# A change to a kernel

A Trainium2 kernel in Tile. Each change is traced through the code before it is run; then its result is given, and at the end why.

## The kernel

This version passes the check below.

~~~python
from contextlib import ExitStack
import concourse.bass as bass
import concourse.tile as tile
from concourse import mybir
from concourse.masks import make_identity
from concourse._compat import with_exitstack
F32 = mybir.dt.float32
BF16 = mybir.dt.bfloat16
AF = mybir.ActivationFunctionType
ALU = mybir.AluOpType
AX = mybir.AxisListType
P = 128
T = 512
NST = 16
NTAP = 4
RANK = 8
GROUP = 16
HEAD = 64
@with_exitstack
def kernel_body(
    ctx: ExitStack,
    tc: tile.TileContext,
    x: bass.AP,
    norm_g: bass.AP,
    norm_b: bass.AP,
    in_w: bass.AP,
    conv_w: bass.AP,
    conv_b: bass.AP,
    xp_w: bass.AP,
    dt_w: bass.AP,
    dt_b: bass.AP,
    a_log: bass.AP,
    d_par: bass.AP,
    op_w: bass.AP,
    proj_w: bass.AP,
    proj_b: bass.AP,
    skip: bass.AP,
    wqk: bass.AP,
    wv: bass.AP,
    b_qkv: bass.AP,
    w_out: bass.AP,
    b_out: bass.AP,
    out: bass.AP,
):
    nc = tc.nc
    B, C, L = x.shape
    NC = C // P
    NT = L // T
    DI = conv_b.shape[0]
    NH = DI // P
    SUB = T // P
    LANE = 32
    CUT = T - T // 4
    BLK = 32
    KS = P // BLK
    NQ = NST // KS
    NJ = P // BLK
    const = ctx.enter_context(tc.tile_pool(name="const", bufs=1))
    small = ctx.enter_context(tc.tile_pool(name="small", bufs=2))
    wk = ctx.enter_context(tc.tile_pool(name="wk", bufs=2))
    LEAD = 2
    dram = ctx.enter_context(tc.tile_pool(name="dram", bufs=2, space=bass.MemoryType.DRAM))
    ps_y = ctx.enter_context(tc.tile_pool(name="ps_y", bufs=1, space=bass.MemoryType.PSUM))
    ps_c = ctx.enter_context(tc.tile_pool(name="ps_c", bufs=1, space=bass.MemoryType.PSUM))
    ps_d = ctx.enter_context(tc.tile_pool(name="ps_d", bufs=LEAD, space=bass.MemoryType.PSUM))
    ps_w = ctx.enter_context(tc.tile_pool(name="ps_w", bufs=4, space=bass.MemoryType.PSUM))
    held, now, due = [0], [None], []
    def work_bank(name, behind=1):
        held[0] += behind
        return ps_w.tile([P, T], F32, tag="w", name=name)
    def free(n=1):
        held[0] -= n
    def later(n, what):
        done = []
        def both():
            what()
            done.append(True)
        if now[0] is None:
            both()
        else:
            due.append((now[0] + n, both))
        return done
    def until(*done):
        while not all(done):
            yield "wait"
    def pause(n):
        return until(later(n, lambda: None))
    def room(when="wait"):
        while now[0] is not None and held[0] >= limit[0]:
            yield when
    limit, norming = [0], []
    def cols(v, b):
        return v[b].rearrange("(c p) l -> p c l", p=P)
    def mm(out_, lhsT, rhs, abreast=1, **how):
        work["mm"] += (0.25 if rhs.dtype == BF16 else 1.0) * rhs.shape[-1] / T / abreast
        nc.tensor.matmul(out_, lhsT, rhs, **how)
    work = {"mm": 0.0}
    def no_tile(spare=0):
        return now[0] is not None and held_x[0] + spare >= TILES
    def new_tile(name):
        held_x[0] += 1
        return wk.tile([P, NC, T], F32, tag="x", name=name, bufs=TILES)
    def load_now(src, name):
        xt = new_tile(name)
        nc.sync.dma_start(xt, src)
        return xt
    def load(src, name):
        while no_tile():
            yield "wait"
        return load_now(src, name)
    TILES = 3
    held_x = [0]
    def free_x():
        held_x[0] -= 1
    def load_x(b, t, why):
        return load(cols(x, b)[:, :, t * T : (t + 1) * T], f"x{why}_{b}_{t}")
    ident = const.tile([P, P], F32, tag="ident", name="ident")
    make_identity(nc, ident)
    ones = const.tile([P, LANE], F32, tag="ones", name="ones")
    nc.vector.memset(ones, 1.0)
    mean = const.tile([P, 1], F32, tag="mean", name="mean")
    nc.vector.memset(mean, 0.0)
    for i in range(NC):
        nc.vector.memset(mean[i * LANE : i * LANE + 1, :], 1.0 / C)
    grp = const.tile([P, P // GROUP, GROUP], F32, tag="grp", name="grp")
    nc.gpsimd.memset(grp, 1.0 / GROUP)
    nc.gpsimd.affine_select(
        out=grp, in_=grp, compare_op=ALU.is_ge, fill=0.0, base=0,
        pattern=[[-GROUP, P // GROUP], [0, GROUP]], channel_multiplier=1,
    )
    nc.gpsimd.affine_select(
        out=grp, in_=grp, compare_op=ALU.is_ge, fill=0.0, base=GROUP - 1,
        pattern=[[GROUP, P // GROUP], [0, GROUP]], channel_multiplier=-1,
    )
    grp = grp.rearrange("p g i -> p (g i)")
    sel = const.tile([P, NQ, KS, BLK], BF16, tag="sel", name="sel")
    nc.vector.memset(sel, 0.0)
    for i in range(1, 4):
        r = slice(i * LANE, (i + 1) * LANE)
        nc.vector.tensor_copy(
            sel[r].rearrange("p q k i -> p (q k) i"),
            ident[r, i * LANE : i * LANE + NST].unsqueeze(2).to_broadcast([LANE, NST, BLK]),
        )
    sel = sel.rearrange("p q k i -> p q (k i)")
    minus = const.tile([P, P], BF16, tag="minus", name="minus")
    nc.vector.memset(minus, 0.0)
    nc.vector.tensor_scalar(minus[2 * LANE :, :], ident[2 * LANE :, :], -1.0, None, ALU.mult)
    fold = const.tile([P, BLK], F32, tag="fold", name="fold")
    for k in range(KS):
        r = slice(k * BLK, (k + 1) * BLK)
        nc.vector.tensor_copy(fold[r, :], ident[r, r])
    eps = const.tile([P, 1], F32, tag="eps", name="eps")
    nc.vector.memset(eps, 1e-5)
    mhalf = const.tile([P, NC], F32, tag="mhalf", name="mhalf")
    nc.vector.memset(mhalf, -0.5)
    def column(v, n, name):
        t = const.tile([P, n], F32, tag=name, name=name)
        nc.scalar.dma_start(t, v.rearrange("(c p) -> p c", p=P))
        return t
    def rows(v, t, queue=nc.scalar):
        queue.dma_start(t, v.rearrange("(c p) f -> p c f", p=P))
        return t
    def const_rows(v, name):
        return rows(v, const.tile([P, v.shape[0] // P, v.shape[1]], F32, tag=name, name=name))
    w_cv = const.tile([P, NTAP, DI], F32, tag="w_cv", name="w_cv")
    w_x = wk.tile([P, DI], F32, tag="bx", name="w_x", bufs=3)
    nc.scalar.dma_start(w_x, in_w[:, 0:DI])
    conv_bc = wk.tile([P, NTAP, DI], F32, tag="h", name="conv_bc", bufs=2)
    nc.scalar.dma_start(conv_bc, conv_w.partition_broadcast(P))
    nc.vector.tensor_tensor(w_cv, conv_bc, w_x.unsqueeze(1).to_broadcast([P, NTAP, DI]), ALU.mult)
    w_z = const.tile([P, DI], F32, tag="w_z", name="w_z")
    nc.scalar.dma_start(w_z, in_w[:, DI : 2 * DI])
    cb = column(conv_b, NH, "cb")
    w_xp = const.tile([P, NH, P], F32, tag="w_xp", name="w_xp")
    nc.vector.memset(w_xp, 0.0)
    for i in range(1, 4):
        nc.scalar.dma_start(
            w_xp[:, :, i * LANE : i * LANE + NST],
            xp_w[:, RANK + NST : RANK + 2 * NST].rearrange("(c p) f -> p c f", p=P),
        )
    nc.scalar.dma_start(
        w_xp[:, :, 0 : RANK + NST],
        xp_w[:, 0 : RANK + NST].rearrange("(c p) f -> p c f", p=P),
    )
    nc.scalar.dma_start(
        w_xp[:, :, LANE + NST : LANE + NST + RANK], xp_w[:, 0:RANK].rearrange("(c p) f -> p c f", p=P)
    )
    w_dt = const.tile([NH * LANE, P], F32, tag="w_dt", name="w_dt")
    nc.vector.memset(w_dt, 0.0)
    for e in range(NH):
        r = e * (LANE + NST)
        nc.scalar.dma_start(w_dt[r : r + RANK, :], dt_w[:, e * P : (e + 1) * P])
    dtb = column(dt_b, NH, "dtb")
    dpar = column(d_par, NH, "dpar")
    dg = const.tile([P, NH, P], F32, tag="dg", name="dg")
    for e in range(NH):
        nc.vector.tensor_scalar(dg[:, e, :], ident, dpar[:, e : e + 1], None, ALU.mult)
    g_sb = column(norm_g, NC, "g_sb")
    b_sb = column(norm_b, NC, "b_sb")
    skd = ident
    a_sb = rows(a_log, wk.tile([P, NH, NST], F32, tag="sq", name="a_sb", bufs=4))
    w_op = const_rows(op_w, "w_op")
    sk = const.tile([P, 1], F32, tag="sk", name="sk")
    nc.scalar.dma_start(sk, skip.partition_broadcast(P))
    w_pr = const_rows(proj_w, "w_pr")
    pb = column(proj_b, NC, "pb")
    w_qk = const_rows(wqk, "w_qk")
    bqk = const.tile([P, 2 * C], BF16, tag="bqk", name="bqk")
    b_all = wk.tile([P, 2 * C], F32, tag="bx", name="b_all", bufs=3)
    nc.scalar.dma_start(b_all, b_qkv[0 : 2 * C].partition_broadcast(P))
    bv = column(b_qkv[2 * C : 3 * C], NC, "bv")
    bo = column(b_out, NC, "bo")
    nc.vector.tensor_copy(bqk, b_all)
    for i in (2, 3):
        r = slice(i * LANE, P)
        nc.vector.tensor_tensor(b_all[r, :], b_all[r, :], bqk[r, :], ALU.subtract)
        nc.vector.tensor_copy(bqk[r, :], b_all[r, :])
    a_k = wk.tile([P, NH, KS, NQ], F32, tag="sq", name="a_k", bufs=4)
    nc.scalar.activation(a_k, a_sb.rearrange("p e (q k) -> p e k q", k=KS), AF.Exp)
    nc.vector.tensor_scalar(a_k, a_k, -1.0, None, ALU.mult)
    a_t = const.tile([P, NH, NJ, NQ], F32, tag="a_t", name="a_t")
    for k in range(KS):
        for j in range(NJ):
            nc.sync.dma_start(
                a_t[k * BLK : (k + 1) * BLK, :, j, :], a_k[j * BLK : (j + 1) * BLK, :, k, :]
            )
    nc.vector.tensor_scalar(skd, ident, sk, None, ALU.mult)
    for o in range(NC):
        pw = work_bank(f"pw_{o}")
        for c in range(NC):
            mm(
                pw[:, 0:1], w_pr[:, c, o * P : (o + 1) * P], b_sb[:, c : c + 1],
                start=(c == 0), stop=(c == NC - 1),
            )
        nc.vector.tensor_tensor(pb[:, o : o + 1], pb[:, o : o + 1], pw[:, 0:1], ALU.add)
    for c in range(NC):
        nc.vector.tensor_scalar(w_pr[:, c, :], w_pr[:, c, :], g_sb[:, c : c + 1], None, ALU.mult)
    def stats_tile(name):
        return small.tile([P, NC, NT, 6], F32, tag="stats", name=name)
    def stats_end(stats, name):
        mv = small.tile([P, NC, 2], F32, tag="mv", name=f"mv_{name}")
        for c in range(NC):
            nc.vector.bn_aggr(mv[:, c, :], stats[:, c, :, :].rearrange("p t s -> p (t s)"))
        cm = small.tile([P, NC], F32, tag="cm", name=f"cm_{name}")
        nc.vector.tensor_copy(cm, mv[:, :, 0])
        pm = work_bank(f"pm_{name}")
        mm(pm[:, 0:NC], grp, cm, start=True, stop=True)
        gm = small.tile([P, NC], F32, tag="gm", name=f"gm_{name}")
        nc.vector.tensor_copy(gm, pm[:, 0:NC])
        dev = small.tile([P, NC], F32, tag="dev", name=f"dev_{name}")
        nc.vector.tensor_tensor(dev, cm, gm, ALU.subtract)
        nc.vector.tensor_tensor(dev, dev, dev, ALU.mult)
        nc.vector.tensor_tensor(dev, dev, mv[:, :, 1], ALU.add)
        pv = work_bank(f"pv_{name}")
        mm(pv[:, 0:NC], grp, dev, start=True, stop=True)
        gr = small.tile([P, NC], F32, tag="gr", name=f"gr_{name}", bufs=4)
        nc.vector.tensor_scalar(gr, pv[:, 0:NC], 1e-5, None, ALU.add)
        free(2)
        nc.gpsimd.tensor_tensor(gr, gr, mhalf, ALU.pow)
        off = small.tile([P, NC], F32, tag="off", name=f"off_{name}", bufs=4)
        ngm = small.tile([P, NC], F32, tag="ngm", name=f"ngm_{name}", bufs=4)
        nc.vector.tensor_scalar(ngm, gm, -1.0, None, ALU.mult)
        nc.vector.tensor_tensor(off, ngm, gr, ALU.mult)
        return gr, off, ngm
    def group_norm(dst, xt, norm):
        gr, off, _ = norm
        for c in range(NC):
            nc.scalar.activation(
                dst[:, c, :], xt[:, c, :], AF.Identity,
                bias=off[:, c : c + 1], scale=gr[:, c : c + 1],
            )
            if c == 1:
                yield "free"
        yield
    def bc(v, n):
        return v.unsqueeze(1).to_broadcast([P, n, v.shape[-1]])
    def layer_norm(v, name, gained):
        def means(parts, what, when):
            yield from room()
            sums = work_bank(f"{what}_sums_{name}")
            for c in range(NC):
                mm(
                    sums[c * LANE : (c + 1) * LANE, :], ones, parts[c],
                    start=True, stop=True, abreast=NC,
                )
            got = wk.tile([P, T], F32, tag="sq", name=f"{what}_got_{name}", bufs=4)
            def take():
                nc.scalar.copy(got, sums)
                free()
            copied = later(2, take)
            yield
            yield from until(copied)
            yield when
            yield from room(when)
            bank = work_bank(f"{what}_{name}")
            mm(bank, mean.to_broadcast([P, P]), got, start=True, stop=True)
            return bank
        while norming:
            yield "wait"
        norming.append(name)
        mu = yield from means([v[:, c, :] for c in range(NC)], "mu", "one ahead")
        yield "wide"
        nc.vector.tensor_tensor(v, v, bc(mu, NC), ALU.subtract)
        free()
        yield "free"
        sqs = []
        for c in range(NC):
            sqs.append(wk.tile([P, T], F32, tag="sq", name=f"sq_{name}_{c}", bufs=4))
            nc.scalar.activation(sqs[c], v[:, c, :], AF.Square)
            if c == 1:
                yield "free"
        var = yield from means(sqs, "var", "two ahead")
        rs = wk.tile([P, T], F32, tag="sq", name=f"rs_{name}", bufs=4)
        def root():
            nc.scalar.activation(rs, var, AF.Ln, bias=eps)
            nc.scalar.activation(var, rs, AF.Exp, scale=-0.5)
        rooted = later(2, root)
        yield
        yield from until(rooted)
        yield "wide"
        nc.vector.tensor_tensor(v, v, bc(var, NC), ALU.mult)
        free()
        norming.clear()
        yield
        if gained:
            for c in range(NC):
                nc.scalar.activation(
                    v[:, c, :], v[:, c, :], AF.Identity,
                    bias=b_sb[:, c : c + 1], scale=g_sb[:, c : c + 1],
                )
                if c % 2:
                    yield "free"
    def normed(xn, pad, prev_pad, b, t, norm):
        body = xn[:, :, NTAP - 1 : NTAP - 1 + T]
        nc.sync.dma_start(body, cols(x, b)[:, :, t * T : (t + 1) * T])
        yield "free"
        if prev_pad is None:
            nc.gpsimd.memset(xn[:, :, 0 : NTAP - 1], 0.0)
        else:
            nc.gpsimd.tensor_copy(xn[:, :, 0 : NTAP - 1], prev_pad)
        yield from group_norm(body, body, norm)
        yield from layer_norm(body, f"a_{b}_{t}", True)
        nc.gpsimd.tensor_copy(pad, xn[:, :, T : T + NTAP - 1])
    def projected(ym, stats, x1, b, t):
        nm = f"{b}_{t}"
        yield from layer_norm(ym, f"b_{nm}", False)
        while no_tile():
            yield "wait"
        xt = new_tile(f"xr_{nm}")
        taken = []
        def take(o, pp):
            nc.scalar.activation(xt[:, o, :], pp, AF.Identity, bias=pb[:, o : o + 1])
            free()
        for o in range(NC):
            yield from room()
            pp = work_bank(f"pp_{nm}_{o}")
            for c in range(NC):
                mm(
                    pp, w_pr[:, c, o * P : (o + 1) * P], ym[:, c, :],
                    start=(c == 0), stop=(c == NC - 1),
                )
                if c == 1:
                    yield "more"
            taken.append(later(2, lambda o=o, pp=pp: take(o, pp)))
            yield
        yield from until(*taken)
        nc.gpsimd.dma_start(xt, cols(x, b)[:, :, t * T : (t + 1) * T], accum_op=ALU.add)
        yield from pause(4)
        for o in range(NC):
            nc.vector.bn_stats(stats[:, o, t, :], xt[:, o, :])
            if o % 2:
                yield
        nc.sync.dma_start(x1, xt)
        later(2, free_x)
    def inputs(f, xn, c, nm):
        xz = f["xz"] = wk.tile([P, 2, NH, T], F32, tag="xz", name=f"xz_{nm}", bufs=3)
        pc = [None] * NH
        def taps(e, ks):
            for k in ks:
                mm(
                    pc[e], w_cv[:, k, e * P : (e + 1) * P], xn[:, c, k : k + T],
                    start=(k == 0), stop=(k == NTAP - 1),
                )
        def take(e):
            nc.scalar.activation(xz[:, 0, e, :], pc[e], AF.Identity, bias=cb[:, e : e + 1])
        for e in range(NH):
            pc[e] = work_bank(f"pc_{nm}_{e}", 0)
            taps(e, range(NTAP // 2))
            yield
            taps(e, range(NTAP // 2, NTAP))
            later(2, lambda e=e: take(e))
            yield
        for e in range(NH):
            pz = work_bank(f"pz_{nm}_{e}", 0)
            mm(
                pz, w_z[:, e * P : (e + 1) * P], xn[:, c, NTAP - 1 : NTAP - 1 + T],
                start=True, stop=True,
            )
            later(2, lambda e=e, pz=pz: nc.scalar.copy(xz[:, 1, e, :], pz))
            yield
    def time_banks(f, nm):
        f["pt"] = [work_bank(f"pt_{nm}_{e}", 0) for e in range(NH)]
        for e in range(NH):
            r = slice(e * LANE, (e + 1) * LANE)
            mm(f["pt"][e], w_dt[r, :], f["dtr"][r, :], start=True, stop=True, abreast=NH)
    def time_steps(f, nm):
        for e in range(NH):
            nc.scalar.activation(
                f["both"][:, 0, e, :], f["pt"][e], AF.Softplus, bias=dtb[:, e : e + 1]
            )
    def to_rows(f, v, nm):
        if v:
            nc.gpsimd.tensor_tensor(f["both"][:, 1], f["both"][:, 0], f["xz"][:, 0], ALU.mult)
        d_rows = dram.tile([P, NH, T], F32, tag=f"d_rows{v}", name=f"d_rows{v}_{nm}")
        nc.sync.dma_start(d_rows, f["both"][:, v])
        f["d_rows", v] = d_rows
    def spread(f, e, nm):
        d = wk.tile([P, 2, NJ, T], F32, tag="d_all", name=f"d_all_{nm}_{e}")
        for v in range(2):
            src = f["d_rows", v].rearrange("(j i) e t -> i e j t", i=BLK)[:, e]
            for k in range(KS):
                nc.sync.dma_start(d[k * BLK : (k + 1) * BLK, v], src)
        f["d_all", e] = d
    def mixers(f, nm):
        pd = work_bank(f"pd_{nm}", 0)
        for e in range(NH):
            mm(pd, w_xp[:, e, :], f["xz"][:, 0, e, :], start=(e == 0), stop=(e == NH - 1))
        yield
        f["both"] = wk.tile([P, 2, NH, T], F32, tag="dt", name=f"dt_{nm}", bufs=1)
        dtr = f["dtr"] = f["both"][0 : 2 * LANE, 1, NH - 1, :]
        nc.scalar.copy(dtr, pd[0 : 2 * LANE, :])
        b_rows = f["b_rows"] = dram.tile([NST, T], F32, tag="b_rows", name=f"b_rows_{nm}", bufs=3)
        nc.sync.dma_start(b_rows, dtr[RANK : RANK + NST, :])
        c_rows = f["c_rows"] = dram.tile(
            [NST, T - CUT], F32, tag="c_rows", name=f"c_rows_{nm}", bufs=3
        )
        nc.sync.dma_start(c_rows, dtr[LANE : LANE + NST, CUT:])
        parts = f["parts"] = wk.tile([P, CUT], BF16, tag="parts", name=f"parts_{nm}", bufs=3)
        nc.scalar.copy(parts, pd[:, :CUT])
        for i in (2, 3):
            yield
            mm(pd[:, :CUT], minus, parts, start=False, stop=True, skip_group_check=True)
            yield
            nc.scalar.copy(parts[i * LANE :, :], pd[i * LANE :, :CUT])
    JJ = NJ // 2
    SLOTS = NH * NQ * JJ
    AWAY = (2, 10)
    BEHIND = [s + 1 for s in AWAY]
    def place(g):
        n, r = divmod(g, SLOTS)
        e, r = divmod(r, NQ * JJ)
        return n, e, *divmod(r, JJ)
    b_all, c_all, c_sb, dAs, bxs, hs, ys = {}, {}, {}, {}, {}, {}, {}
    def for_states(dst, rows_, q):
        for k in range(KS):
            nc.sync.dma_start(
                dst[k * BLK : (k + 1) * BLK, :], rows_[q * KS + k, :].partition_broadcast(BLK)
            )
    def b_row(g):
        n, e, q, _ = place(g)
        b_all[g // JJ] = wk.tile([P, T], F32, tag="b_all", name=f"b_all_{g}", bufs=3)
        for_states(b_all[g // JJ], fs[n]["b_rows"], q)
    def c_tail(g):
        n, e, q, _ = place(g)
        c_sb[g // JJ] = wk.tile([P, T - CUT], F32, tag="c_sb", name=f"c_sb_{g}", bufs=2)
        for_states(c_sb[g // JJ], fs[n]["c_rows"], q)
    def c_row(g):
        n, e, q, _ = place(g)
        got = ps_c.tile([P, CUT], F32, tag="c", name=f"c_all_{g}")
        mm(got, sel[:, q, :], fs[n]["parts"], start=True, stop=True)
        c_all[g // JJ] = got
    def decay(k):
        n, e, q, jj = place(k // 2)
        j = jj * 2 + k % 2
        dAs[k] = ps_d.tile([P, T], F32, tag="dA", name=f"dA_{k}")
        nc.scalar.activation(
            dAs[k], fs[n]["d_all", e][:, 0, j, :], AF.Exp, scale=a_t[:, e, j, q : q + 1]
        )
    def drive(g):
        n, e, q, jj = place(g)
        bxs[g] = wk.tile([P, 2, T], F32, tag="bx", name=f"bx_{g}", bufs=3)
        nc.gpsimd.tensor_tensor(
            bxs[g], fs[n]["d_all", e][:, 1, jj * 2 : jj * 2 + 2, :], bc(b_all[g // JJ], 2), ALU.mult
        )
    def slot(g, last, after):
        n, e, q, jj = place(g)
        b, t, c = steps[n]
        if g + 2 < last:
            drive(g + 2)
        if jj == 0:
            if g + 3 * JJ < last:
                b_row(g + 3 * JJ)
            hs[g // JJ] = wk.tile([P, NJ, T], F32, tag="h", name=f"h_{g}", bufs=2)
        elif g + 1 < last:
            c_tail(g + 1)
        h = hs[g // JJ]
        for i in range(2):
            j = jj * 2 + i
            nc.vector.tensor_tensor_scan(
                h[:, j, :], dAs.pop(2 * g + i), bxs[g][:, i, :],
                0.0 if t == 0 else st[:, c, e, q, j : j + 1], ALU.mult, ALU.add,
            )
            if 2 * g + i + LEAD < 2 * last:
                decay(2 * g + i + LEAD)
            if i == 0 and g and (g - 1) % SLOTS not in BEHIND:
                product(g - 1, last)
        del bxs[g]
        if jj == JJ - 1:
            nc.gpsimd.tensor_copy(st[:, c, e, q, :], h[:, :, T - 1])
            nc.gpsimd.tensor_tensor(
                h[:, :, CUT:], h[:, :, CUT:], bc(c_sb.pop(g // JJ), NJ), ALU.mult
            )
        if g % SLOTS in BEHIND:
            product(g, last)
        after()
    def product(g, last):
        _, _, _, jj = place(g)
        own = hs[g // JJ][:, jj * 2 : jj * 2 + 2, :CUT]
        nc.vector.tensor_tensor(own, own, bc(c_all[g // JJ], 2), ALU.mult)
        if jj == JJ - 1:
            if g + 1 < last:
                c_row(g + 1)
            fold_states(g)
    def fold_states(g):
        n, e, q, _ = place(g)
        if q == 0:
            ys[n, e] = ps_y.tile([P, T], F32, tag="y", name=f"y_{n}_{e}")
            mm(ys[n, e], dg[:, e, :], fs[n]["xz"][:, 0, e, :], start=True, stop=False)
        h = hs.pop(g // JJ)
        for j in range(NJ):
            mm(
                ys[n, e][j * BLK : (j + 1) * BLK, :], fold, h[:, j, :],
                start=False, stop=(q == NQ - 1), abreast=NJ,
            )
    def take_y(f, n, e):
        nc.scalar.copy(f["xz"][:, 0, e, :], ys.pop((n, e)))
    def gate(f, e):
        nc.gpsimd.tensor_tensor(
            f["xz"][:, 1, e, :], f["xz"][:, 1, e, :], f["xz"][:, 0, e, :], ALU.mult
        )
    def out_proj(f, xn, c, nm):
        po = f["po"] = work_bank(f"po_{nm}", 0)
        mm(po, skd, xn[:, c, NTAP - 1 : NTAP - 1 + T], start=True, stop=False)
        for e in range(NH):
            mm(po, w_op[:, e, :], f["xz"][:, 1, e, :], start=False, stop=(e == NH - 1))
    def with_skip(f, xn, c):
        nc.scalar.copy(xn[:, c, NTAP - 1 : NTAP - 1 + T], f["po"])
    def stats0(stats, b):
        for t in range(NT):
            xt = yield from load_x(b, t, "s")
            yield
            for c in range(NC):
                nc.vector.bn_stats(stats[:, c, t, :], xt[:, c, :])
                if c == NC - 1:
                    later(1, free_x)
                if c % 2:
                    yield "wait" if c == NC - 1 else None
    def attention(b, x1s, stats):
        both = wk.tile([P, NC, C], F32, tag="m3", name=f"kq_{b}", bufs=1)
        kq = both[:, 0, 0 : C // 2].rearrange("p (c d) -> p c d", c=NC)
        tiles = {}
        def fetch(t, why, spare=1):
            if t < NT and t not in tiles and not no_tile(spare):
                x1 = load_now(x1s[t], f"x{why}_{b}_{t}")
                tiles[t] = x1, pause(2)
        def fetched(t, why):
            fetch(t, why)
            while t not in tiles:
                yield "wait"
                fetch(t, why, 0)
            x1, landing = tiles.pop(t)
            yield from landing
            return x1
        qk, ready = {}, {}
        def relu(i, pq):
            nc.scalar.activation(qk[i], pq, AF.Relu)
            free()
        def add(pk, first):
            if first:
                nc.vector.tensor_copy(kq, pk)
            else:
                nc.vector.tensor_tensor(kq, pk, kq, ALU.add)
            free()
        def sums(v):
            yield from until(ready.pop(2 * v), ready.pop(2 * v + 1))
            yield from room()
            q, k = qk.pop(2 * v), qk.pop(2 * v + 1)
            pk = work_bank(f"pk_{b}_{v}")[:, 0 : C // 2].rearrange("p (c d) -> p c d", c=NC)
            for p in range(NC):
                for i in range(P // HEAD):
                    r = slice(p * P + i * HEAD, p * P + (i + 1) * HEAD)
                    mm(
                        pk[i * HEAD : (i + 1) * HEAD, p, :], q[:, r], k[:, r],
                        start=(p == 0), stop=(p == NC - 1), skip_group_check=True,
                    )
            return later(2, lambda: add(pk, v == 0))
        fetch(0, "a")
        yield
        norm = stats_end(stats, f"b{b}")
        yield
        for v in range(NT * SUB):
            t, u = divmod(v, SUB)
            if u == 0:
                gn = yield from fetched(t, "a")
                yield "free"
                yield from group_norm(gn, gn, norm)
            for j in range(2):
                yield from room()
                i = 2 * v + j
                pq = work_bank(f"pq_{b}_{i}")
                mm(
                    pq, sel[:, 0, 0:1].to_broadcast([P, P]), bqk[:, j * C : (j + 1) * C],
                    start=True, stop=False,
                )
                for c in range(NC):
                    mm(
                        pq, gn[:, c, u * P : (u + 1) * P], w_qk[:, c, j * C : (j + 1) * C],
                        start=False, stop=(c == NC - 1),
                    )
                    if c == 1:
                        yield "more"
                qk[i] = both[:, 1 + i % 3, :]
                ready[i] = later(2, lambda i=i, pq=pq: relu(i, pq))
                if u:
                    fetch(t + 1, "a")
                if (u, j) == (SUB - 1, 1):
                    later(1, free_x)
                yield
                if v and j == 0:
                    yield from sums(v - 1)
                    yield
        added = yield from sums(NT * SUB - 1)
        yield
        yield from until(added)
        m2 = yield from load(w_out.rearrange("(c p) f -> p c f", p=P), f"w_o_{b}")
        w_v = yield from load(wv.rearrange("(c p) f -> p c f", p=P), f"w_v_{b}")
        kqn = wk.tile([P, NC, P], F32, tag="res", name=f"kqn_{b}", bufs=1)
        nc.gpsimd.memset(kqn, 0.0)
        nrm = small.tile([P, NC], F32, tag="nrm", name=f"nrm_{b}")
        nc.vector.tensor_reduce(nrm, kq, AX.X, ALU.add)
        nc.vector.tensor_scalar(nrm, nrm, 1e-6, None, ALU.add)
        nc.vector.reciprocal(nrm, nrm)
        for i in range(P // HEAD):
            r = slice(i * HEAD, (i + 1) * HEAD)
            nc.vector.tensor_tensor(
                kqn[r, :, r], kq[r, :, :],
                nrm[r, :].unsqueeze(2).to_broadcast([HEAD, NC, HEAD]), ALU.mult,
            )
        yield
        taken = []
        def take2(p, pm):
            nc.scalar.copy(m2[:, p, :], pm)
            free()
        for p in range(NC):
            yield from room()
            pm = work_bank(f"pm2_{b}_{p}")
            mm(pm, kqn[:, p, :], m2[:, p, :], start=True, stop=True)
            taken.append(later(2, lambda p=p, pm=pm: take2(p, pm)))
            yield
        yield from until(*taken)
        gr, _, ngm = norm
        m3 = wk.tile([P, NC, C], F32, tag="m3", name=f"m3_{b}", bufs=1)
        taken = []
        def take3(m, pm):
            nc.scalar.activation(m3[:, m, :], pm, AF.Copy, scale=gr[:, m : m + 1])
            free()
        for m in range(NC):
            yield from room()
            pm = work_bank(f"pm3_{b}_{m}")
            for p in range(NC):
                mm(
                    pm, w_v[:, p, m * P : (m + 1) * P], m2[:, p, :],
                    start=(p == 0), stop=(p == NC - 1),
                )
                if p == 1:
                    yield "more"
            taken.append(later(2, lambda m=m, pm=pm: take3(m, pm)))
            yield
        yield from until(*taken)
        fetch(0, "b")
        ob = small.tile([P, NC], F32, tag="ob", name=f"ob_{b}")
        taken = []
        def offset(o, pm):
            nc.vector.tensor_tensor(ob[:, o : o + 1], pm[:, 0:1], bo[:, o : o + 1], ALU.add)
            free()
        for o in range(NC):
            yield from room()
            pm = work_bank(f"pob_{b}_{o}")
            for p in range(NC):
                mm(
                    pm[:, 0:1], m2[:, p, o * P : (o + 1) * P], bv[:, p : p + 1],
                    start=(p == 0), stop=False,
                )
            for m in range(NC):
                mm(
                    pm[:, 0:1], m3[:, m, o * P : (o + 1) * P], ngm[:, m : m + 1],
                    start=False, stop=(m == NC - 1),
                )
            taken.append(later(2, lambda o=o, pm=pm: offset(o, pm)))
            yield
        yield from until(*taken)
        free_x()
        free_x()
        for o in range(NC):
            for k in range(P // BLK):
                r = slice(k * BLK, (k + 1) * BLK)
                v = m3[r, o, o * P + k * BLK : o * P + (k + 1) * BLK]
                nc.vector.tensor_tensor(v, v, fold[r, :], ALU.add)
        def store(t, o, pp):
            res = wk.tile([P, T], F32, tag="res", name=f"res_{b}_{t}_{o}", bufs=1)
            nc.scalar.activation(res, pp, AF.Identity, bias=ob[:, o : o + 1])
            nc.sync.dma_start(cols(out, b)[:, o, t * T : (t + 1) * T], res)
            free()
        for t in range(NT):
            x1 = yield from fetched(t, "b")
            for o in range(NC):
                yield from room()
                pp = work_bank(f"pr_{b}_{t}_{o}")
                for m in range(NC):
                    mm(
                        pp, m3[:, m, o * P : (o + 1) * P], x1[:, m, :],
                        start=(m == 0), stop=(m == NC - 1),
                    )
                    if m == 1:
                        yield "more"
                later(2, lambda t=t, o=o, pp=pp: store(t, o, pp))
                fetch(t + 1, "b")
                if o == NC - 1:
                    later(1, free_x)
                yield
    steps = [(b, t, c) for b in range(B) for t in range(NT) for c in range(NC)]
    N = len(steps)
    names = [f"{b}_{t}_{c}" for b, t, c in steps]
    fs = [{} for _ in steps]
    xn, pads = {}, {}
    norms, stats1, x1s = {}, {}, {}
    st = const.tile([P, NC, NH, NQ, NJ], F32, tag="st", name="st")
    def run(pieces):
        for _ in pieces:
            pass
    def input_norm(b):
        stats = stats_tile(f"st0_{b}")
        yield from stats0(stats, b)
        norms[b] = stats_end(stats, f"a{b}")
        yield
    def tile_norm(b, t):
        xn[b, t] = wk.tile([P, NC, NTAP - 1 + T], F32, tag="xn", name=f"xn_{b}_{t}", bufs=3)
        pads[b, t] = small.tile([P, NC, NTAP - 1], F32, tag="pad", name=f"pad_{b}_{t}")
        yield from normed(
            xn[b, t], pads[b, t], pads[b, t - 1] if t else None, b, t, norms[b]
        )
    def leave(b, t):
        if t == 0:
            stats1[b] = stats_tile(f"st1_{b}")
            x1s[b] = [
                dram.tile([P, NC, T], F32, tag="x1", name=f"x1_{b}_{i}", bufs=3 * NT)
                for i in range(NT)
            ]
        ym = xn[b, t][:, :, NTAP - 1 : NTAP - 1 + T]
        yield from projected(ym, stats1[b], x1s[b][t], b, t)
        if t == NT - 1:
            add_to(rest, attention(b, x1s[b], stats1[b]))
    def step_inputs(n):
        b, t, c = steps[n]
        return inputs(fs[n], xn[b, t], c, names[n])
    def silu(n):
        nc.scalar.activation(fs[n]["xz"], fs[n]["xz"], AF.Silu)
    ahead, late, rest, light = [], [], [], []
    def add_to(queue, pieces):
        queue.append([pieces, None])
    ANYWHERE = ("wide", "one ahead", "two ahead")
    def one(queue, may=ANYWHERE):
        while queue:
            if queue[0][1] not in (None, "wait", "more", "free") and queue[0][1] not in may:
                return False
            queue[0][1] = next(queue[0][0], queue)
            if queue[0][1] is not queue:
                return queue[0][1] != "wait"
            queue.pop(0)
        return False
    run(input_norm(0))
    run(tile_norm(0, 0))
    run(step_inputs(0))
    silu(0)
    run(mixers(fs[0], names[0]))
    b_row(0)
    c_tail(0)
    time_banks(fs[0], names[0])
    time_steps(fs[0], names[0])
    for v in range(2):
        to_rows(fs[0], v, names[0])
    spread(fs[0], 0, names[0])
    for g in range(JJ, 3 * JJ, JJ):
        b_row(g)
    c_row(0)
    for g in range(2):
        drive(g)
    run(step_inputs(1))
    silu(1)
    run(mixers(fs[1], names[1]))
    nc.scalar.preload_act_table_set("natural_log_exp_and_others")
    for k in range(LEAD):
        decay(k)
    with tc.manual_schedule():
        credit, seen, mix, held[0], held_x[0] = 0.0, work["mm"], iter(()), 0, 0
        for n, (b, t, c) in enumerate(steps):
            f, nm = fs[n], names[n]
            before = fs[n - 1] if n else None
            nxt = fs[n + 1] if n + 1 < N else None
            front = step_inputs(n + 2) if n + 2 < N else iter(())
            last_mix, mix = mix, mixers(fs[n + 2], names[n + 2]) if n + 2 < N else iter(())
            if c == 0 and (t + 1 < NT or b + 1 < B):
                add_to(ahead, tile_norm(b, t + 1) if t + 1 < NT else tile_norm(b + 1, 0))
            if c == 0 and t == 0 and b + 1 < B:
                add_to(light, input_norm(b + 1))
            assert c != 2 or not ahead
            for s in range(SLOTS):
                def after():
                    nonlocal credit, seen
                    now[0] = n * SLOTS + s
                    for what in [w for at, w in due if at <= now[0]]:
                        what()
                    due[:] = [d for d in due if d[0] > now[0]]
                    if s == 0 and before is not None:
                        take_y(before, n - 1, 1)
                    if s == SLOTS // 2:
                        take_y(f, n, 0)
                    if s < 1:
                        next(last_mix, None)
                    if s == 1:
                        spread(f, 1, nm)
                        if before is not None:
                            gate(before, 1)
                        if nxt is not None:
                            time_banks(nxt, names[n + 1])
                    if s == 2 and nxt is not None:
                        nc.scalar.preload_act_table_set("softplus")
                        time_steps(nxt, names[n + 1])
                        nc.scalar.preload_act_table_set("natural_log_exp_and_others")
                    if s == 5 and before is not None:
                        pb_, pt_, pc_ = steps[n - 1]
                        with_skip(before, xn[pb_, pt_], pc_)
                        if pc_ == NC - 1:
                            add_to(late, leave(pb_, pt_))
                    if s in (2, 4, 5, 6, 7, 8):
                        next(front, None)
                    if s == 3 and nxt is not None:
                        to_rows(nxt, 0, names[n + 1])
                        to_rows(nxt, 1, names[n + 1])
                    if s == 3 and before is not None:
                        pb_, pt_, pc_ = steps[n - 1]
                        out_proj(before, xn[pb_, pt_], pc_, names[n - 1])
                    if s == 9:
                        gate(f, 0)
                        if nxt is not None:
                            spread(nxt, 0, names[n + 1])
                    if s == 10 and n + 2 < N:
                        silu(n + 2)
                        nc.scalar.preload_act_table_set("natural_log_exp_and_others")
                    if s >= 11:
                        next(mix, None)
                    may = [
                        what for k, what in ((0, "wide"), (1, "one ahead"), (2, "two ahead"))
                        if any(a - 2 * k <= s <= a - k for a in AWAY) or (k == 2 and s >= SLOTS - 2)
                    ]
                    if light and light[0][1] == "wait" or s in AWAY and not any(
                        q and q[0][1] == "wide" for q in (ahead, late)
                    ):
                        one(light)
                    limit[0] = 3 if 9 <= s < 13 else 2
                    credit = min(credit + 3.5 - (work["mm"] - seen), 2.6)
                    busy = False
                    for queue in (ahead, late, rest):
                        kind = queue[0][1] if queue else None
                        if queue is ahead or kind == "free" or credit > 0 or kind == "more" and not busy:
                            start = work["mm"]
                            one(queue, ANYWHERE if queue is ahead and (c, s) > (1, 4) else may)
                            credit -= work["mm"] - start
                            busy = busy or work["mm"] - start > 1
                    seen = work["mm"]
                slot(n * SLOTS + s, N * SLOTS, after)
            fs[n - 1].clear() if n else None
        product(N * SLOTS - 1, N * SLOTS)
        now[0] = None
        for _, what in due:
            what()
    take_y(fs[N - 1], N - 1, 1)
    gate(fs[N - 1], 1)
    out_proj(fs[N - 1], xn[B - 1, NT - 1], NC - 1, names[N - 1])
    with_skip(fs[N - 1], xn[B - 1, NT - 1], NC - 1)
    add_to(late, leave(B - 1, NT - 1))
    while late or rest:
        one(late) or one(rest)
def kernel(**inputs):
    import numpy as _np
    import concourse.bacc as _bacc
    import concourse.tile as _tile
    from concourse import mybir as _mybir
    from concourse.bass_utils import run_bass_kernel_spmd as _run
    a = {k: _np.asarray(v) for k, v in inputs.items()}
    x = a["x"]
    n_b, n_c, hh, ww = x.shape
    l0 = {k[8:]: v for k, v in a.items() if k.startswith("L0_conv_")}
    l1 = {k[8:]: v for k, v in a.items() if k.startswith("L1_conv_")}
    heads = n_c // HEAD
    laid = {
        "x": x.reshape(n_b, n_c, hh * ww),
        "norm_g": l0["norm_g"],
        "norm_b": l0["norm_b"],
        "in_w": l0["in_proj_w"].T,
        "conv_w": l0["conv_w"].T,
        "conv_b": l0["conv_b"],
        "xp_w": l0["x_proj_w"].T,
        "dt_w": l0["dt_proj_w"].T,
        "dt_b": l0["dt_proj_b"],
        "a_log": l0["A_log"],
        "d_par": l0["D_param"],
        "op_w": l0["out_proj_w"].T,
        "proj_w": l0["proj_w"].T,
        "proj_b": l0["proj_b"],
        "skip": l0["skip_scale"],
        "wqk": l1["w_qkv"][: 2 * n_c].T,
        "wv": l1["w_qkv"][2 * n_c :],
        "b_qkv": l1["b_qkv"],
        "w_out": l1["w_out"].reshape(n_c, HEAD, heads).transpose(2, 1, 0).reshape(n_c, n_c),
        "b_out": l1["b_out"],
    }
    nc = _bacc.Bacc("TRN2", target_bir_lowering=False, num_devices=1)
    arrays, args = {}, []
    for name, v in laid.items():
        v = _np.ascontiguousarray(v)
        arrays[f"in_{name}_dram"] = v
        args.append(
            nc.dram_tensor(f"in_{name}_dram", v.shape, _mybir.dt.from_np(v.dtype), kind="ExternalInput").ap()
        )
    args.append(
        nc.dram_tensor("out_0_dram", (n_b, n_c, hh * ww), _mybir.dt.from_np(_np.dtype("float32")), kind="ExternalOutput").ap()
    )
    with _tile.TileContext(nc) as tc:
        kernel_body(tc, *args)
    r = _run(nc, [arrays], core_ids=[0])
    return r.results[0]["out_0_dram"].reshape(n_b, n_c, hh, ww)
~~~

## The check

Each version is built for the chip and then run in the instruction-level simulator with its race detector on. The run must end, and the outputs must be finite and agree with the reference within bounds. A version can fail by a data race, a semaphore race, a deadlock, NaN or inf, wrong values, a read of memory that it has not written, or a refusal by the build. The simulator fills memory that was never written with NaN and refuses most reads of bytes that still belong to an earlier tile. Tile gives a tile its slot at its first write; tiles of one tag take their slots in the order in which the code first writes them, while other ready work may be reordered; a deadlock over slots is found when the kernel is built.

## Change 1, to the kernel above

~~~diff
--- before.py
+++ after.py
@@ -58,12 +58,12 @@
     const = ctx.enter_context(tc.tile_pool(name="const", bufs=1))
     small = ctx.enter_context(tc.tile_pool(name="small", bufs=2))
     wk = ctx.enter_context(tc.tile_pool(name="wk", bufs=2))
-    LEAD = 2
+    LEAD = 3
     dram = ctx.enter_context(tc.tile_pool(name="dram", bufs=2, space=bass.MemoryType.DRAM))
     ps_y = ctx.enter_context(tc.tile_pool(name="ps_y", bufs=1, space=bass.MemoryType.PSUM))
     ps_c = ctx.enter_context(tc.tile_pool(name="ps_c", bufs=1, space=bass.MemoryType.PSUM))
     ps_d = ctx.enter_context(tc.tile_pool(name="ps_d", bufs=LEAD, space=bass.MemoryType.PSUM))
-    ps_w = ctx.enter_context(tc.tile_pool(name="ps_w", bufs=4, space=bass.MemoryType.PSUM))
+    ps_w = ctx.enter_context(tc.tile_pool(name="ps_w", bufs=3, space=bass.MemoryType.PSUM))
     held, now, due = [0], [None], []
     def work_bank(name, behind=1):
         held[0] += behind
@@ -287,7 +287,7 @@
             def take():
                 nc.scalar.copy(got, sums)
                 free()
-            copied = later(2, take)
+            copied = later(1, take)
             yield
             yield from until(copied)
             yield when
@@ -314,7 +314,7 @@
         def root():
             nc.scalar.activation(rs, var, AF.Ln, bias=eps)
             nc.scalar.activation(var, rs, AF.Exp, scale=-0.5)
-        rooted = later(2, root)
+        rooted = later(1, root)
         yield
         yield from until(rooted)
         yield "wide"
@@ -361,7 +361,7 @@
                 )
                 if c == 1:
                     yield "more"
-            taken.append(later(2, lambda o=o, pp=pp: take(o, pp)))
+            taken.append(later(1, lambda o=o, pp=pp: take(o, pp)))
             yield
         yield from until(*taken)
         nc.gpsimd.dma_start(xt, cols(x, b)[:, :, t * T : (t + 1) * T], accum_op=ALU.add)
@@ -388,7 +388,7 @@
             taps(e, range(NTAP // 2))
             yield
             taps(e, range(NTAP // 2, NTAP))
-            later(2, lambda e=e: take(e))
+            later(1, lambda e=e: take(e))
             yield
         for e in range(NH):
             pz = work_bank(f"pz_{nm}_{e}", 0)
@@ -396,7 +396,7 @@
                 pz, w_z[:, e * P : (e + 1) * P], xn[:, c, NTAP - 1 : NTAP - 1 + T],
                 start=True, stop=True,
             )
-            later(2, lambda e=e, pz=pz: nc.scalar.copy(xz[:, 1, e, :], pz))
+            later(1, lambda e=e, pz=pz: nc.scalar.copy(xz[:, 1, e, :], pz))
             yield
     def time_banks(f, nm):
         f["pt"] = [work_bank(f"pt_{nm}_{e}", 0) for e in range(NH)]
@@ -593,7 +593,7 @@
                         pk[i * HEAD : (i + 1) * HEAD, p, :], q[:, r], k[:, r],
                         start=(p == 0), stop=(p == NC - 1), skip_group_check=True,
                     )
-            return later(2, lambda: add(pk, v == 0))
+            return later(1, lambda: add(pk, v == 0))
         fetch(0, "a")
         yield
         norm = stats_end(stats, f"b{b}")
@@ -620,7 +620,7 @@
                     if c == 1:
                         yield "more"
                 qk[i] = both[:, 1 + i % 3, :]
-                ready[i] = later(2, lambda i=i, pq=pq: relu(i, pq))
+                ready[i] = later(1, lambda i=i, pq=pq: relu(i, pq))
                 if u:
                     fetch(t + 1, "a")
                 if (u, j) == (SUB - 1, 1):
@@ -655,7 +655,7 @@
             yield from room()
             pm = work_bank(f"pm2_{b}_{p}")
             mm(pm, kqn[:, p, :], m2[:, p, :], start=True, stop=True)
-            taken.append(later(2, lambda p=p, pm=pm: take2(p, pm)))
+            taken.append(later(1, lambda p=p, pm=pm: take2(p, pm)))
             yield
         yield from until(*taken)
         gr, _, ngm = norm
@@ -674,7 +674,7 @@
                 )
                 if p == 1:
                     yield "more"
-            taken.append(later(2, lambda m=m, pm=pm: take3(m, pm)))
+            taken.append(later(1, lambda m=m, pm=pm: take3(m, pm)))
             yield
         yield from until(*taken)
         fetch(0, "b")
@@ -696,7 +696,7 @@
                     pm[:, 0:1], m3[:, m, o * P : (o + 1) * P], ngm[:, m : m + 1],
                     start=False, stop=(m == NC - 1),
                 )
-            taken.append(later(2, lambda o=o, pm=pm: offset(o, pm)))
+            taken.append(later(1, lambda o=o, pm=pm: offset(o, pm)))
             yield
         yield from until(*taken)
         free_x()
@@ -723,7 +723,7 @@
                     )
                     if m == 1:
                         yield "more"
-                later(2, lambda t=t, o=o, pp=pp: store(t, o, pp))
+                later(1, lambda t=t, o=o, pp=pp: store(t, o, pp))
                 fetch(t + 1, "b")
                 if o == NC - 1:
                     later(1, free_x)
@@ -825,7 +825,7 @@
                         take_y(before, n - 1, 1)
                     if s == SLOTS // 2:
                         take_y(f, n, 0)
-                    if s < 1:
+                    if s < 2:
                         next(last_mix, None)
                     if s == 1:
                         spread(f, 1, nm)
@@ -837,7 +837,7 @@
                         nc.scalar.preload_act_table_set("softplus")
                         time_steps(nxt, names[n + 1])
                         nc.scalar.preload_act_table_set("natural_log_exp_and_others")
-                    if s == 5 and before is not None:
+                    if s == 4 and before is not None:
                         pb_, pt_, pc_ = steps[n - 1]
                         with_skip(before, xn[pb_, pt_], pc_)
                         if pc_ == NC - 1:
@@ -857,7 +857,7 @@
                     if s == 10 and n + 2 < N:
                         silu(n + 2)
                         nc.scalar.preload_act_table_set("natural_log_exp_and_others")
-                    if s >= 11:
+                    if s >= 12:
                         next(mix, None)
                     may = [
                         what for k, what in ((0, "wide"), (1, "one ahead"), (2, "two ahead"))
@@ -867,8 +867,8 @@
                         q and q[0][1] == "wide" for q in (ahead, late)
                     ):
                         one(light)
-                    limit[0] = 3 if 9 <= s < 13 else 2
-                    credit = min(credit + 3.5 - (work["mm"] - seen), 2.6)
+                    limit[0] = 1 if s in (SLOTS - 1, 0, 1, 2) else 2
+                    credit = min(credit + 4.0 - (work["mm"] - seen), 2.6)
                     busy = False
                     for queue in (ahead, late, rest):
                         kind = queue[0][1] if queue else None
@@ -879,6 +879,7 @@
                             busy = busy or work["mm"] - start > 1
                     seen = work["mm"]
                 slot(n * SLOTS + s, N * SLOTS, after)
+                print("DBG", n, s, held[0], held_x[0], [q[0][1] if q else None for q in (ahead, late, rest)], len(rest), round(credit,2))
             fs[n - 1].clear() if n else None
         product(N * SLOTS - 1, N * SLOTS)
         now[0] = None
~~~

### Trace

1. The hunks in order.
 - `LEAD` 2→3, which also sets `ps_d` bufs; `ps_w` 4→3.
 - Every evacuation of a work bank moves from `later(2, …)` to `later(1, …)`: `take`, `root`, the projections, the taps, `pz`, `add`, `relu`, `take2`, `take3`, `offset`, `store`.
 - `last_mix` is called at s = 0 and 1 instead of s = 0 only.
 - `with_skip` moves from s = 5 to s = 4.
 - `mix` starts at s = 12 instead of 11.
 - `limit` becomes 1 at s = 15, 0, 1, 2 and 2 elsewhere (before, 3 at 9..12 and 2 elsewhere). Credit refill becomes 4.0.
 - A Python `print` is added, which emits no instruction.

2. PSUM space. Each tile here is at most [128, 512] fp32, 2 KiB per partition, one bank. `ps_y` 1 + `ps_c` 1 + `ps_d` 3 + `ps_w` 3 = 8 banks, and the Trainium skill's PSUM page gives 8 per partition. It fits exactly.

3. Does `LEAD = 3` read a tile that does not yet exist? NH = 2 (`fold_states`, `take_y` and the slot plan use e = 0, 1), NQ = 4, JJ = 2, so SLOTS = 16. At slot g, `decay(2 * g + i + LEAD)` reaches index 2g+4, slot g+2. Slot 6 reaches index 16, the first of e = 1, whose `spread(f, 1, nm)` was issued at s = 1. Slot 14 reaches index 32, the first of step n+1, whose `spread(nxt, 0, …)` was issued at s = 9. Before the loop indices 0, 1, 2 are written from `d_all` (0, 0). Each new decay follows the scan that pops the tile three earlier, so three `dA` banks suffice.

4. Does `mixers` still finish? Its pieces are six calls: `pd` matmuls; copies; minus; copy; minus; copy. They now fall at s = 12, 13, 14, 15, then 0 and 1 of the next step. `if s < 2: next(last_mix, None)` stands ahead of `time_banks` in `after`, so the last read of `pd` is issued before `pt_0` is first written. `both` has one buffer; its previous tile is last read by `to_rows` at s = 3, before s = 13. Closed.

5. Is `front` in order with `later(1)`? s=2 first half of pc_0, s=4 second half (due 5), s=5 take then pc_1, s=6 rest (due 7), s=7 take then pz_0 (due 8), s=8 copy then pz_1 (due 9). `silu(n + 2)` comes at s = 10. All four writes of `xz` precede it.

6. `with_skip` at s = 4 reads `po`, written by `out_proj` at s = 3, and `add_to(late, leave(…))` follows it in the same slot. The order holds.

7. Counting live `w` banks per slot, fixed ones (`behind=0`) plus held ones, against 3:
 - s = 12..14: pd + 2 = 3.
 - s = 15, 0: pd + 1, or pd + 2 carried.
 - s = 1: pt_0, pt_1 + 1 = 3.
 - s = 2: `time_steps` reads both pt before pc_0 is written: pc_0 + 1 = 2.
 - s = 3: pc_0 (taken at 5) + po (read at 4) + `limit` 2 = 4.
 - s = 4: po is read at the start: pc_0 + 2 = 3.
 - s = 5..8: one front bank + 2 = 3.
 Only s = 3 passes 3. In the earlier version that slot was pc_0 + po + 2 = 4 against four buffers. The list `(SLOTS - 1, 0, 1, 2)` does not contain 3.

8. Can held really be 2 at s = 3? One queue alone holds at most one bank with `later(1)`, since its take runs before its next allocation. Two queues are needed. `ahead` at c = 0: s=0 the DMA, s=1 two channels of `group_norm`, s=2 the other two, s=3 `layer_norm` → `room()` → `mu_sums`. That is precisely s = 3 when `norming` is empty. `rest` (attention of an earlier batch) may have taken a `pq` or `pr` bank at s = 2 and yielded `"more"`, which leaves held = 1. At s = 3 `room()` sees 1 < 2 and lets `mu_sums` through as the fourth bank. This needs a second batch; B is read from `x.shape` and its value is not printed, but `light`, `input_norm(b + 1)` and per-batch dictionaries serve B > 1.

9. Is the fourth bank merely a delay, with ACT freeing po soon after? Follow that case. `mu_sums` registers `copied = later(1, take)`, due at s = 4. In `after` of s = 4 the loop `for what in [w for at, w in due …]` runs first, so ACT receives `nc.scalar.copy(got, sums)` ahead of `with_skip`. The Trainium skill's PSUM page says ScalarE queues are strict FIFO. The copy waits for the `mu_sums` matmul; that matmul waits for a slot. The slots are held by pc_0 (read on ACT at s = 5), po (read by `with_skip`, behind the copy on ACT) and the `rest` bank. The `rest` bank is finished after `ahead` in s = 3, since queues run as `(ahead, late, rest)`; its PE matmuls stand behind the blocked one, and its take is due after the copy.

10. So PE waits for ACT and ACT waits for PE: a ring over slots. In the milder order, where `mu_sums` is third and a fresh `pq` is fourth, the pq take is not yet due at s = 4, so `with_skip` frees po and the wait resolves if queues advance per engine.

11. `stats_end` in attention takes banks with no `room()` check. It reads pm before writing pv, so it adds one bank at a time, but in a full slot it too may ask for a fourth.

12. Other effects: `assert c != 2 or not ahead`. With `mu` at s = 8, wide at 10, `var` at 14 and wide at s = 2 of c = 1, `ahead` ends near (1, 5); a missed window is caught by `ANYWHERE` after (1, 4). The assert is likely kept. Dependencies through tiles are all generated, so no race is indicated.

13. Forecast: the balance of banks is exact everywhere except s = 3, where four live tiles meet three slots and the evacuation order on ACT can close a ring. A slot deadlock found at build is most likely; the doubt is whether B and the credit make the two queues meet at that slot.

Verdict before the run: it deadlocks (chance of passing: 33 in 100).

### Result

The version deadlocked.

~~~text
DeadlockException: Deadlock detected!
Tile mu_sums_a_3_2_43533 (needed by I-43534, InstMatmult from kernel.py::96) is waiting for a slot of tag 'w' of pool 'ps_w' (bufs=3); all of that tag's slots are held by pc_3_1_2_0_43492, po_3_0_3_43529, pq_2_5_43497.
Tile bx_1609_43616 (needed by I-43617, InstTensorTensor from kernel.py::482) is waiting for a slot of tag 'bx' of pool 'wk' (bufs=3); all of that tag's slots are held by bx_1606_43541, bx_1607_43560, bx_1608_43580.
Tile b_all_1614_43639 (needed by I-43640, InstDMACopy from kernel.py::456) is waiting for a slot of tag 'b_all' of pool 'wk' (bufs=3); all of that tag's slots are held by b_all_1608_43465, b_all_1610_43543, b_all_1612_43582.
If the tiles on a line above must be live at the same time, raise bufs= for their tag or give some of them another tag.
  line 940, in kernel: with _tile.TileContext(nc) as tc:
~~~

## Trying a fix

Step 8 found this; step 9 gives the ring. At s = 3, `pc_3_1_2_0`, `po_3_0_3` and `pq_2_5` hold all three `w` slots; `mu_sums_a_3_2` is fourth. `limit` must stay 1 there. `stats_end` (step 7) needs `room()` too.

~~~diff
--- before.py
+++ after.py
@@ -597,4 +597,5 @@
         fetch(0, "a")
         yield
+        yield from room()
         norm = stats_end(stats, f"b{b}")
         yield
@@ -742,4 +743,5 @@
         stats = stats_tile(f"st0_{b}")
         yield from stats0(stats, b)
+        yield from room()
         norms[b] = stats_end(stats, f"a{b}")
         yield
@@ -868,5 +870,5 @@
                     ):
                         one(light)
-                    limit[0] = 1 if s in (SLOTS - 1, 0, 1, 2) else 2
+                    limit[0] = 1 if s in (SLOTS - 1, 0, 1, 2, 3) else 2
                     credit = min(credit + 4.0 - (work["mm"] - seen), 2.6)
                     busy = False
~~~

At s = 3 the held bank joins pc_0 and po, three in all; `mu_sums` can follow at s = 4, after the pq is taken, still before its window at s = 8. Both `stats_end` calls now take their banks one at a time within the limit. The risk is a bank carried by "more" or "wide" into s = 1 or 3, or shifted timing that trips the `ahead` assert; both look unlikely. Chance of passing: 82 in 100.

The patched version passed the check.

The run confirms that the patch cures the fault for the check; the patched version was not run on a chip. It gives up one overlap: with a bank held at s = 3, another waits for s = 4. "`limit` must stay 1 there" is too strong: issuing `with_skip` ahead of the due copy would also open this ring. The `stats_end` guards rest on step 11, not on step 7 as the try writes, and "needs" is not shown: no run tested them alone. "within the limit" is inexact: `held` rises by two before `free(2)`.

## Why change 1 failed

The rule is the code's slot count together with the order on each engine. Tile hands out a slot of tag `w` when an earlier tile's last use is over, so a tile beyond `bufs` is safe only if at least one earlier tile can reach its last use without waiting for the new tile's own work. The first kernel had the same four banks at s = 3, and `bufs=4` protected it.

On a chip. The build stops while the instructions are being ordered, so no program exists and nothing reaches a chip.

The trace in hindsight. The forecast was right. Steps 7 to 9 decided it: the count of 4 at s = 3, `mu_sums` landing exactly there, and the copy issued ahead of `with_skip`. One false step: 13 says "exact everywhere except s = 3", but step 7 counts 2 at s = 2, and with no fixed bank at s = 9 to 11 the limit gives 2, against 3 buffers.

The result settles the doubt over B: the names show batch 3 with attention of batch 2. Step 10's milder order is not the one the message shows. Step 11's ungated banks in `stats_end` were not what the message names; the patched version gates them as well, so its pass does not show whether they needed it.

To carry over. When a bank pool shrinks and a per-slot limit is retuned, add the fixed and the limited live banks for each slot, and where the sum exceeds the buffers check whether at least one bank can be freed by work, matmuls and read alike, that does not stand on any engine behind work that waits for the new tile.
